# A change to a kernel

A Trainium2 kernel in raw Bass. Each change is traced through the code before it is run; then its result is given, and at the end why.

## The inputs

From the reference program:

~~~python
kernel_name = 'mk_hybrid_d1_jaxref_r4_8a3b77'
~~~

The reference program's inputs, by name, type and shape:

~~~text
L0_attn_a_x: float32 [8, 1024, 256]
L0_attn_a_Wq: float32 [256, 256]
L0_attn_a_Wk: float32 [256, 256]
L0_attn_a_Wv: float32 [256, 256]
L0_attn_a_Wo: float32 [256, 256]
L0_attn_b_maa_x: float32 [256]
L0_attn_b_maa_w: float32 [256]
L0_attn_b_maa_k: float32 [256]
L0_attn_b_maa_v: float32 [256]
L0_attn_b_maa_r: float32 [256]
L0_attn_b_maa_g: float32 [256]
L0_attn_b_maa_w1: float32 [256, 160]
L0_attn_b_maa_w2: float32 [5, 32, 256]
L0_attn_b_Wr: float32 [256, 256]
L0_attn_b_Wk: float32 [256, 256]
L0_attn_b_Wv: float32 [256, 256]
L0_attn_b_Wo: float32 [256, 256]
L0_attn_b_gate_w1: float32 [256, 64]
L0_attn_b_gate_w2: float32 [64, 256]
L0_attn_b_time_decay: float32 [256]
L0_attn_b_decay_w1: float32 [256, 64]
L0_attn_b_decay_w2: float32 [64, 256]
L0_attn_b_u: float32 [4, 64]
L0_attn_b_ln_g: float32 [256]
L0_attn_b_ln_b: float32 [256]
L0_ffn_w_gate: int32 [768, 256]
L0_ffn_w_up: int32 [768, 256]
L0_ffn_w_down: int32 [256, 768]
~~~

## The kernel

This version passes the check below. Parts that the changes do not touch are left out, as marked.

~~~python
import concourse.bass as bass
from concourse import mybir
from contextlib import ExitStack
NB, T, D = 8, 1024, 256
NT = T // 128
HALF = 512
NC = D // 128
NH, DH = 16, 16
HG = 4
NG = NH // HG
HID = 768
NM = HID // 128
DMIX, NMIX = 32, 5
DLOW = 64
WH = 64
NEG = -1.0e38
RING = 6
# ... lines 18 to 23 stand in the diff
    return [(j, f) for j in range(NT) for f in (0, 1) if 128 * j < HALF * (f + 1)]
def max_pieces():
    out = []
    for i in range(NT):
# ... lines 28 to 32 left out
DIAG_UNITS = [len(UNITS) * g + u for g in range(NG) for u, (j, f) in enumerate(UNITS) if 128 * j >= HALF * f]
# ... lines 34 to 48 left out
def psum_plan():
    p = []
    def add(b, kind, ns, who):
        p.extend(((b, kind, i), who) for i in ns)
    def ffn(b, k):
# ... lines 54 to 60 left out
        if k == 1:
            if b + 1 < NB:
                add(b + 1, "ln0", (0, 1), "act")
            add(b, "ln2", (0, 1), "act")
        elif b + 1 < NB:
# ... lines 66 to 72 left out
    for b in range(NB):
        nxt = b + 1 if b + 1 < NB else None
        def ahead(kind, ns, who):
            if nxt is not None:
                add(nxt, kind, ns, who)
        for t in range(NSC + DELAY):
            if t < NSC:
                add(b, "max", (t,), "dve")
            if t in V_AT:
                add(b, "v", (2 + V_AT.index(t),), "act")
# ... lines 83 to 86 left out
        add(b, "o", range(3), "dve")
        add(b, "ln1", (0, 1), "dve")
        add(b, "o", (3,), "dve")
        ffn(b, 1)
# ... lines 91 to 99 stand in the diff
        add(b, "gateh", (0, 1), "act")
        ahead("qk", (2, 3), "dve")
        add(b, "mix", range(12, 16), "dve")
        add(b, "w", range(4), "act")
        add(b, "r", range(4), "act")
        add(b, "mix", range(16, 20), "dve")
# ... lines 106 to 115 left out
        ahead("qk", (4, 5), "dve")
        add(b, "zt", (0, 1), "act")
        add(b, "ob", (0, 1), "dve")
        ahead("qk", (6, 7), "dve")
# ... lines 120 to 126 left out
NTH = {key: n for n, (key, _) in enumerate(PLAN)}
_seen = {"act": 0, "dve": 0}
RANK = []
for _, _who in PLAN:
    _seen[_who] += 1
    RANK.append(_seen[_who])
def build(nc, x_in, w_at, cs, b_vec, b_mat, ffn_w, consts, out):
# ... lines 134 to 137 left out
    with ctx:
        def sb(name, shape, dt=f32):
            return ctx.enter_context(nc.sbuf_tensor(name, shape, dt))
        sems = []
        def sem(name):
            s = ctx.enter_context(nc.semaphore(name))
            sems.append(s)
            return s
        xres = sb("xres", [128, NT, D])
        xT = sb("xT", [128, NC, 1 + T])
        attn = sb("attn", [128, NT, HG, 128])
        xn = attn[:, :, :, :].rearrange("p i g t -> p i (g t)")[:, :, 0:D]
        spare = attn[:, :, :, :].rearrange("p i g t -> p i (g t)")[:, :, D:2 * D]
        rope = sb("rope", [128, 2, T])
        wqkv = sb("wqkv", [128, NC, 3 * D])
        wo = sb("wo", [128, NG, D])
        wgu = sb("wgu", [128, NC, 2 * HID], f32r)
        wd = sb("wd", [128, NM, D], f32r)
        wide_row = sb("wide_row", [128, 128])
# ... lines 157 to 163 stand in the diff
        vec = sb("vec", [128, 8, NC])
        ident = sb("ident", [128, 128])
        identb = sb("identb", [128, 128], bf16)
        causal = sb("causal", [128, 128], bf16)
        sumT = sb("sumT", [128, 2, HALF])
        recip = sb("recip", [128, 2, HALF // 32])
        lmask = sb("lmask", [128, LEVELS, 64], i32)
        dmask = sb("dmask", [128, 128], i32)
        half_neg = sb("half_neg", [128, 8])
        stats = sb("stats", [128, NT, 6])
        mv = sb("mv", [128, NT, 2])
        rstd = sb("rstd", [128, NT])
        mxp = sb("mxp", [128, 2, HG, 12])
        augf = sb("augf", [128, HG * NT])
        aug = sb("aug", [128, 3, HG, NT], bf16)
        augT = sb("augT", [96, 2, 128], bf16)
        stats0 = sb("stats0", [128, NT, 6])
        mv0 = sb("mv0", [128, NT, 2])
        rstd0 = sb("rstd0", [128, NT])
        gst = sb("gst", [128, 8, 6])
        gmv = sb("gmv", [128, 2, 8, 2])
        grs = sb("grs", [128, 2, 8])
        ARENA_AT = -(-nc.sbuf_base // 32) * 32
        ARENA = 125 * 256
        arena = sb("arena", [128, ARENA])
        def region(first, n, dt=f32):
            assert first + n <= ARENA
            a = arena[:, first:first + n]
            return a if dt == f32 else a.bitcast(dt)
        def rounded(name, first, shape):
            assert first + shape[1] * shape[2] <= ARENA
            return nc.alloc_sbuf_tensor_at(name, shape, f32r, offset=ARENA_AT + 4 * first)
        def ct(a):
            return a.rearrange("p (c t) -> p c t", c=NC)
        HIGH = 16384
        LAST = ARENA - 2048
        x0T = ct(region(LAST, 2048))
        qst = region(0, 8192, bf16).rearrange("p (h t) -> p h t", h=NH)
        kst = region(8192, 8192, bf16).rearrange("p (h t) -> p h t", h=NH)
        pt = region(HIGH, 6144).rearrange("p (u h t) -> p u h t", u=3, h=HG)
        vp = region(HIGH + 6144, 4096).rearrange("p (i h d) -> p i h d", i=NT, h=NH)
        rden = region(HIGH + 10240, 1024).rearrange("p (f t) -> p f t", f=2)
        xh = rounded("xh", HIGH, [128, NC, T])
        xl = rounded("xl", HIGH + 2048, [128, NC, T])
        turn = region(HIGH + 4096, 512 * TURNS).rearrange("p (r t) -> p r t", r=TURNS)
        hh = rounded("hh", HIGH + 4096 + 512 * TURNS, [128, SLOTS, HALF])
        hl = rounded("hl", HIGH + 4096 + 512 * (TURNS + SLOTS), [128, SLOTS, HALF])
        assert HIGH + 4096 + 512 * (TURNS + 2 * SLOTS) <= LAST
        xx = ct(region(0, 2048))
# ... lines 213 to 218 stand in the diff
        ku = ct(region(11264, 2048))
        tot = ct(region(13312, 2048))
        turned_half = [region(15360 + 512 * k, 512).rearrange("p (a n) -> p a n", a=2) for k in (0, 1)]
        xf = region(HIGH, 4096).rearrange("p (b c t) -> p b c t", b=2, c=NC)
        A = region(HIGH, 4096).rearrange("p (c n h t) -> p c n h t", c=NC, n=NT, h=2)
        qd = region(HIGH + 4096, 4096).rearrange("p (c h t) -> p c h t", c=NC, h=2)
        gt = region(HIGH + 8192, 2048).rearrange("p (i n) -> p i n", i=NT)
        vt = region(HIGH + 10240, 2048).rearrange("p (i n) -> p i n", i=NT)
        spl = [region(at, 3072, bf16).rearrange("p (k s t) -> p k s t", k=4, s=3) for at in (HIGH + 8192, 12288)]
        S = region(HIGH + 12288, 1024).rearrange("p (c n j) -> p c n j", c=NC, n=NT)
        assert HIGH + 13312 <= LAST
        zT = xT[:, :, 1:1 + T]
        ta = [spare[:, 2 * k:2 * k + 2, :] for k in range(4)]
        parts = nc.dram_tensor("parts", (2, 2, 3, DH, NH // 2, T), bf16).ap()
        ones_dram = nc.dram_tensor("ones_dram", (3, NH, T), bf16).ap()
        PB = [ctx.enter_context(nc.psum_tensor(f"PB{i}", [128, 512], f32)) for i in range(8)]
        s_w = sem("weights_loaded")
        s_cast = sem("weights_cast")
        s_zero = sem("consts_zeroed")
# ... lines 238 to 241 left out
        filled = sem("psum_filled")
# ... lines 243 to 258 left out
        parts_out = [[sem(f"parts_out{m}_{k}") for k in range(4)] for m in (0, 1)]
# ... lines 260 to 267 left out
        attn_normed = sem("attn_normed")
        tanh_done = [sem("tanh_done1"), sem("tanh_done3")]
        x_high = [sem("x_high1"), sem("x_high3")]
        h_high = [sem("h_high1"), sem("h_high3")]
# ... lines 272 to 277 stand in the diff
        a_zeroed = sem("a_zeroed")
        ku_done = sem("ku_done")
        tot_done = sem("tot_done")
        q_updated = sem("q_updated")
# ... lines 282 to 295 left out
        def wait_filled(eng, b, kind, i):
            eng.wait_ge(filled, NTH[b, kind, i] + 1)
        def wait_emptied(eng, b, kind, i):
            n = NTH[b, kind, i]
            eng.wait_ge(emptied[PLAN[n][1]], RANK[n])
# ... lines 301 to 304 left out
        NW = 2 * NC * HID + NM * D
        WF_AT, WR_AT, ONES_AT = 20 * 1024, 10 * 1024, 26 * 1024
        FLAG_AT = WF_AT - 1
        wf = arena[:, WF_AT:WF_AT + NW]
# ... lines 309 to 314 stand in the diff
            def _(sp):
                def load(dst, src):
# ... lines 317 to 323 stand in the diff
                load(rope[:, 1, :], cs[1])
# ... lines 325 to 333 stand in the diff
                load(low2[DLOW:128, 1, :], b_mat[9])
                load(vec[:, :, :], b_vec[0].rearrange("p (k c) -> p k c", c=NC))
                for k in range(2):
                    load(lng[:, k, :], b_vec[1 + k].partition_broadcast(128))
                load(ident[:, :], consts[0][:, 0:128])
                load(arena[:, 8192:8320], consts[0][:, 128:256])
                load(lmask[:, :, :], consts[1][:, 0:448].rearrange("p (l t) -> p l t", l=LEVELS))
                load(dmask[:, :], consts[1][:, 448:576])
                ai = arena[:, :].bitcast(i32)
# ... lines 343 to 349 stand in the diff
                sp.dma_start(wgu[:, :, HID:2 * HID].bitcast(f32), up).then_inc(s_raw, 16)
                sp.dma_start(wd[:, :, :].bitcast(f32), down).then_inc(s_raw, 16)
                sp.wait_ge(s_split, 5)
# ... lines 353 to 374 stand in the diff
                dve.wait_ge(s_split, 2)
                dve.tensor_tensor(arena[:, 0:NW], wf, wr[:, 0, :].bitcast(f32), ALU.subtract).then_inc(s_split, 1)
                dve.wait_ge(s_split, 3)
                dve.tensor_scalar(arena[:, 0:NW], arena[:, 0:NW], 0.0, None, ALU.not_equal).then_inc(s_split, 1)
                dve.wait_ge(s_split, 4)
                dve.reduce_max(arena[:, FLAG_AT:FLAG_AT + 1], arena[:, 0:NW], axis=AX.X).then_inc(s_split, 1)
                dve.wait_ge(s_flag, 16)
                dve.reduce_max(arena[0:1, WR_AT - 1:WR_AT], wide_row[0:1, :], axis=AX.X).then_inc(s_split, 1)
                dve.wait_ge(s_split, 6)
                dve.tensor_copy(wide_flag[0:1, :], arena[0:1, WR_AT - 1:WR_AT])
                dve.tensor_copy(causal[:, :], arena[:, 8192:8320])
                dve.tensor_copy(identb[:, :], ident[:, :]).then_inc(s_cast, 1)
        def stack_loads(sp, p, m):
            heads = slice(8 * m, 8 * m + 8)
            for k in range(4):
                sp.wait_ge(parts_out[m][k], 48 * (p + 1))
            for run, (first, n) in enumerate(RUNS):
                for blk in range(first, first + n):
                    sp.dma_start(qst[DH * blk:DH * blk + DH, heads, :],
                                 parts[m, 0, run, :, :, :]).then_inc(stacked[m], 16)
            for first, n in RUNS:
                sp.dma_start(kst[DH * first:DH * (first + n), heads, :],
                             parts[m, 1, 0:n, :, :, :].rearrange("s d h t -> (s d) h t")).then_inc(stacked[m], 16)
            if m:
                sp.dma_start(kst[AUG:AUG + 3, :, :], ones_dram).then_inc(ones_loaded, 16)
# ... lines 400 to 403 left out
        with nc.Block() as block:
            @block.sync
            def _(sp):
                def rows(a, b, f):
                    return a[b, HALF * f:HALF * f + HALF, :].rearrange("(i p) c -> p i c", p=128)
                def x0_in(p):
                    for f in (0, 1):
                        sp.dma_start(x0[:, 4 * f:4 * f + 4, :], rows(x_in, p, f)).then_inc(x0_loaded[f], 16)
                def x_in_again(b):
                    for f in (0, 1):
                        if b:
                            sp.wait_ge(stored[f], 16 * b)
                        sp.dma_start(xres[:, 4 * f:4 * f + 4, :], rows(x_in, b, f)).then_inc(x_loaded[f], 16)
                def parts_store(p, es):
                    for e in es:
                        m, f, q = unit(e)
                        sp.wait_ge(lo_done, 8 * p + e + 1)
                        for s in range(3):
                            sp.dma_start(parts[m, q, s, :, :, HALF * f:HALF * f + HALF].rearrange("d h t -> h d t"),
# ... lines 423 to 425 left out
                stack_loads(sp, 0, 0)
                parts_store(0, range(4, 8))
                stack_loads(sp, 0, 1)
                for b in range(NB):
                    x_in_again(b)
                    for g in range(NG):
                        wait_emptied(sp, b, "aug", g)
                        for r in range(3):
                            sp.dma_start(qst[AUG + r:AUG + r + 1, HG * g:HG * g + HG, :],
                                         augT[32 * r:32 * r + 32, g % 2, :]).then_inc(aug_loaded[g], 16)
# ... lines 436 to 441 stand in the diff
                        stack_loads(sp, b + 1, 0)
                        parts_store(b + 1, range(4, 8))
                        stack_loads(sp, b + 1, 1)
                    for f in (0, 1):
                        sp.wait_ge(resid[3], 4 * b + 2 * f + 2)
                        sp.dma_start(rows(out, b, f), xres[:, 4 * f:4 * f + 4, :]).then_inc(stored[f], 16)
                for f in (0, 1):
                    sp.wait_ge(stored[f], 16 * NB)
            @block.gpsimd
            def _(pool):
# ... lines 452 to 460 left out
                for b in range(NB):
                    ahead = b + 1 < NB
# ... lines 463 to 489 left out
                    def h_low_part(k, s, e):
                        pool.wait_ge(h_high[s], 2 * NM * b + e + 1)
                        pool.tensor_tensor(hl[:, e % SLOTS, :], turn[:, e % TURNS, :], hh[:, e % SLOTS, :].bitcast(f32),
                                           ALU.subtract).then_inc(h_low[s], 1)
                    for e in range(2 * NM):
                        h_low_part(1, 0, e)
                        if e == 1 and ahead:
                            ln_scale(0, b + 1, 0)
                        if e == 9:
                            ln_scale(2, b, 0)
                    ln_scale(2, b, 1)
                    pool.memset(qd[0:64, :, 1, :], 0.0).then_inc(qd_zeroed, 1)
# ... lines 502 to 513 stand in the diff
                    for l in range(LEVELS):
                        if l:
                            pool.wait_ge(tot_done, LEVELS * b + l)
                        dst = tot[:, :, at_:at_ + n]
                        s2 = src.rearrange("p c (n a) -> p c n a", a=2)
# ... lines 519 to 533 left out
                    for n in range(4):
# ... lines 535 to 546 left out
                        pool.tensor_tensor(z, z, lng[:, 1:2, :].broadcast_to([128, 2, D]), ALU.add).then_inc(gn_chain, 1)
# ... lines 548 to 554 left out
            def _(act):
                def x0T_copy(p, f):
                    for n in (2 * f, 2 * f + 1):
                        wait_filled(act, p, "ln0", n)
                        act.activation(x0T[:, n % 2, HALF * f:HALF * f + HALF], bank(p, "ln0", n)[:, :],
                                       ACT.Copy).then_inc(act_emptied, 1)
                def high(p, e):
                    act.wait_ge(roped, 8 * p + e + 1)
                    act.activation(halves(spl[e // 4][:, e % 4, 0, :]), ta[e % 4], ACT.Copy).then_inc(hi_done, 1)
                def mid(p, e):
                    act.wait_ge(rem_done, 8 * p + e + 1)
                    act.activation(halves(spl[e // 4][:, e % 4, 1, :]), ta[e % 4], ACT.Copy).then_inc(mid_done, 1)
# ... lines 567 to 575 left out
                for b in range(NB):
                    ahead = b + 1 < NB
# ... lines 578 to 582 left out
                    for n in range(4):
                        wait_filled(act, b, "v", n)
                        act.activation(vp[:, 2 * n:2 * n + 2, :, 0:DH],
                                       bank(b, "v", n)[:, :].rearrange("p (i h d) -> p i h d", i=2, h=NH),
                                       ACT.Copy).then_inc(act_emptied, 1)
                    def pv_out(g):
                        act.wait_ge(pv_units, (NG * b + g + 1) * len(UNITS))
                        for f in (0, 1):
                            act.activation(attn[:, 4 * f:4 * f + 4, g, :],
                                           PB[6 + f][:, :].rearrange("p (i t) -> p i t", i=4),
                                           ACT.Copy).then_inc(pv_copied, 1)
# ... lines 594 to 605 left out
                    def xT_copy(ns):
                        for n in ns:
                            f, c = n // 2, n % 2
                            wait_filled(act, b, "ln2", n)
                            act.activation(xT[:, c, 1 + HALF * f:1 + HALF * f + HALF], bank(b, "ln2", n)[:, :],
                                           ACT.Copy).then_inc(act_emptied, 1)
                    def ffn(k, s):
                        def x_parts(ns):
                            for n in ns:
                                f, c = n // 2, n % 2
                                wait_filled(act, b, f"ln{k}", n)
                                act.activation(xh[:, c, HALF * f:HALF * f + HALF], bank(b, f"ln{k}", n)[:, :],
                                               ACT.Copy).then_inc(x_high[s], 1)
                        def h_part(e):
# ... lines 620 to 622 left out
                            act.activation(hh[:, e % SLOTS, :], turn[:, e % TURNS, :], ACT.Copy).then_inc(h_high[s], 1)
# ... lines 624 to 636 left out
                    if ahead:
                        x0T_copy(b + 1, 0)
                    xT_copy((0, 1))
                    def lora_out(ns):
                        for n in ns:
                            l, f = n % 2, n // 2
# ... lines 643 to 648 stand in the diff
                        high(b + 1, 0)
                        high(b + 1, 1)
                    lora_out((2, 3))
                    if ahead:
# ... lines 653 to 659 left out
                    hidden_out("dech", 64)
                    if ahead:
                        x0T_copy(b + 1, 1)
                    hidden_out("gateh", 0)
                    if ahead:
                        high(b + 1, 2)
                        high(b + 1, 3)
                    for n in range(4):
                        c, f = n % 2, n // 2
                        w = wdec[:, c, HALF * f:HALF * f + HALF]
                        wait_filled(act, b, "w", n)
                        act.activation(w, bank(b, "w", n)[:, :], ACT.Exp, bias=vec[:, 6, c:c + 1]).then_inc(decay_exp, 1)
                        act.wait_ge(decay_exp, 4 * b + n + 1)
                        act.activation(w, w, ACT.Exp, scale=-1.0).then_inc(act_emptied, 1)
                    act.wait_ge(qd_zeroed, 2 * b + 2)
                    for n in range(4):
                        c, f = n % 2, n // 2
                        wait_filled(act, b, "r", n)
                        act.activation(qd[0:64, c, 0, HALF * f:HALF * f + HALF], bank(b, "r", n)[0:64, :], ACT.Copy)
                        act.activation(qd[64:128, c, 1, HALF * f:HALF * f + HALF], bank(b, "r", n)[64:128, :],
                                       ACT.Copy).then_inc(act_emptied, 1)
                    if ahead:
                        mid(b + 1, 2)
                        mid(b + 1, 3)
                    for n in range(4):
                        c, f = n % 2, n // 2
                        wait_filled(act, b, "k", n)
                        act.activation(kk[:, c, HALF * f:HALF * f + HALF], bank(b, "k", n)[:, :],
                                       ACT.Copy).then_inc(act_emptied, 1)
                    if ahead:
                        for k in range(4):
                            act.wait_ge(parts_out[0][k], 48 * (b + 2))
                    for n in range(4):
                        wait_filled(act, b, "vb", n)
                        act.activation(vt[:, 2 * n:2 * n + 2, :], bank(b, "vb", n)[:, :].rearrange("p (i n) -> p i n", i=2),
                                       ACT.Copy).then_inc(act_emptied, 1)
                    for n in range(4):
                        wait_filled(act, b, "g", n)
                        act.activation(gt[:, 2 * n:2 * n + 2, :], bank(b, "g", n)[:, :].rearrange("p (i n) -> p i n", i=2),
                                       ACT.Copy).then_inc(act_emptied, 1)
                    for n in range(4):
                        wait_filled(act, b, "kt", n)
                        act.activation(kn[:, n // 2, 4 * (n % 2):4 * (n % 2) + 4, :],
                                       bank(b, "kt", n)[:, :].rearrange("p (n i) -> p n i", n=4),
                                       ACT.Copy).then_inc(act_emptied, 1)
                    for n in range(4):
                        f, c = n // 2, n % 2
                        wait_filled(act, b, "zt", n)
                        act.activation(zT[:, c, HALF * f:HALF * f + HALF], bank(b, "zt", n)[:, :],
                                       ACT.Copy).then_inc(act_emptied, 1)
                        if ahead and n % 2:
# ... lines 711 to 716 left out
            def _(dve):
# ... lines 718 to 723 left out
                def ln_norm(k, b, f, src, dst, v_, r_):
                    dve.wait_ge(ln_aggr[k], 8 * b + 4 * f + 4)
                    dve.wait_ge(ln_rstd[k], 2 * b + f + 1)
                    for i in range(4 * f, 4 * f + 4):
                        dve.tensor_scalar(dst[:, i, :], src[:, i, :], v_[:, i, 0:1], r_[:, i:i + 1],
                                          ALU.subtract, ALU.mult).then_inc(ln_out[k], 1)
# ... lines 730 to 736 left out
                def rotary(p, e):
                    f = e // 2 % 2
                    ps = halves(bank(p, "qk", e)[:, :])
                    cos, sin = (halves(rope[:, r, HALF * f:HALF * f + HALF]) for r in (0, 1))
                    main, turned = ta[e % 4], turned_half[e % 2]
                    if e >= 4:
                        dve.wait_ge(lo_done, 8 * p + e - 3)
                    if e >= 2:
                        dve.wait_ge(roped, 8 * p + e - 1)
                    wait_filled(dve, p, "qk", e)
                    dve.stream_shuffle(turned, ps, ROTATE).then_inc(rot_chain, 1)
                    dve.tensor_tensor(main, ps, cos, ALU.mult).then_inc(dve_emptied, 1)
                    dve.wait_ge(rot_chain, 16 * p + 2 * e + 1)
                    dve.tensor_tensor(turned, turned, sin, ALU.mult).then_inc(rot_chain, 1)
                    wait_emptied(dve, p, "qk", e)
                    dve.wait_ge(rot_chain, 16 * p + 2 * e + 2)
                    dve.tensor_tensor(main, main, turned, ALU.add).then_inc(roped, 1)
                def remainder(p, e):
                    dve.wait_ge(hi_done, 8 * p + e + 1)
                    dve.tensor_tensor(ta[e % 4], ta[e % 4], halves(spl[e // 4][:, e % 4, 0, :]),
                                      ALU.subtract).then_inc(rem_done, 1)
                def low(p, e):
                    dve.wait_ge(mid_done, 8 * p + e + 1)
                    dve.tensor_tensor(halves(spl[e // 4][:, e % 4, 2, :]), ta[e % 4], halves(spl[e // 4][:, e % 4, 1, :]),
                                      ALU.subtract).then_inc(lo_done, 1)
                def pair(what, p, e):
                    what(p, e)
                    what(p, e + 1)
# ... lines 765 to 767 left out
                for e in (0, 2, 4, 6):
                    pair(rotary, 0, e)
                    pair(remainder, 0, e)
                    pair(low, 0, e)
                for b in range(NB):
                    ahead = b + 1 < NB
# ... lines 774 to 821 left out
                    for g in range(NG):
# ... lines 823 to 835 left out
                        dve.scalar_tensor_tensor(out=af, in0=mg[:, :, 0:8], scalar=-1.0, in1=aug[:, 0, :, :],
                                                 op0=ALU.mult, op1=ALU.subtract).then_inc(aug_chain, 1)
# ... lines 838 to 840 left out
                        dve.tensor_tensor(af, af, aug[:, 1, :, :], ALU.subtract).then_inc(aug_chain, 1)
# ... lines 842 to 847 left out
                    def x_low(k, s, ns):
                        for n in ns:
                            f, c = n // 2, n % 2
                            cols = slice(HALF * f, HALF * f + HALF)
                            dve.wait_ge(x_high[s], 4 * b + n + 1)
                            dve.tensor_tensor(xl[:, c, cols], bank(b, f"ln{k}", n)[:, :], xh[:, c, cols].bitcast(f32),
                                              ALU.subtract).then_inc(dve_emptied, 1)
# ... lines 855 to 873 left out
                    def ffn(k, s):
                        for e in range(2 * NM):
                            if e == 2:
                                x_low(k, s, (2, 3))
                                if k == 1 and ahead:
# ... lines 879 to 885 left out
                            if e == 4 and k == 1 and ahead:
# ... lines 887 to 889 left out
                    def differences(n):
                        f, c = n // 2, n % 2
                        cols = slice(HALF * f, HALF * f + HALF)
                        now = xT[:, c, 1 + HALF * f:1 + HALF * f + HALF]
                        wait_emptied(dve, b, "ln2", n)
                        dve.tensor_tensor(xx[:, c, cols], xT[:, c, cols], now, ALU.subtract).then_inc(xx_done, 1)
                        dve.wait_ge(xx_done, 4 * b + n + 1)
                        dve.scalar_tensor_tensor(out=xxx[:, c, cols], in0=xx[:, c, cols], scalar=vec[:, 0, c:c + 1],
                                                 in1=now, op0=ALU.mult, op1=ALU.add).then_inc(xxx_done, 1)
                    def mixed(n):
                        mi, f, c = n // 4, n // 2 % 2, n % 2
                        cols = slice(HALF * f, HALF * f + HALF)
                        if mi == 2:
                            wait_filled(dve, b, "dech", 1)
                        if mi == 3:
                            wait_filled(dve, b, "gateh", 1)
                        if mi == 4:
                            wait_filled(dve, b, "r", 3)
                        wait_filled(dve, b, "mix", n)
                        fi = MIX_ORDER[mi]
                        dve.scalar_tensor_tensor(out=xf[:, mi % 2, c, cols], in0=bank(b, "mix", n)[:, :],
                                                 scalar=vec[:, 1 + fi, c:c + 1], in1=xx[:, c, cols],
                                                 op0=ALU.add, op1=ALU.mult).then_inc(dve_emptied, 1)
                    differences(0)
                    differences(1)
                    down(1, 2)
# ... lines 916 to 927 stand in the diff
                                x0_means(b + 1, 1)
                            if n == 3:
                                pair(low, b + 1, 0)
                            if n == 7:
                                x0_norm(b + 1, 1)
                            if n == 11:
                                pair(rotary, b + 1, 2)
                            if n == 15:
                                pair(remainder, b + 1, 2)
                    if ahead:
                        pair(low, b + 1, 2)
# ... lines 939 to 949 left out
                    for l in range(LEVELS):
                        m = 1 << l
                        tm = wdec if l == 0 else tot[:, :, 1024 - 1024 // (m // 2):1024 - 1024 // m]
                        for c in range(NC):
# ... lines 954 to 964 left out
                            for h in (0, 1):
                                p = slice(64 * h, 64 * h + 64)
# ... lines 967 to 985 left out
                    for n in range(4):
# ... lines 987 to 997 left out
                        dve.tensor_tensor(z.rearrange("p i (h j) -> p i h j", j=WH),
                                          bank(b, "y", n)[:, :].rearrange("p (i h j) -> p i h j", i=2, j=WH),
                                          gmv[:, n % 2, :, 0:1].rearrange("p (i h) a -> p i h a", i=2).broadcast_to([128, 2, 4, WH]),
                                          ALU.subtract).then_inc(dve_emptied, 1)
                        wait_emptied(dve, b, "y", n)
                        dve.tensor_tensor(z, z, lng[:, 0:1, :].broadcast_to([128, 2, D]), ALU.mult).then_inc(gn_lng, 1)
                    if ahead:
                        pair(rotary, b + 1, 4)
                    for n in range(4):
                        if n == 2 and ahead:
                            pair(rotary, b + 1, 6)
                        if n == 3:
                            if ahead:
                                pair(remainder, b + 1, 6)
                            x_low(3, 1, (0, 1))
                        residual("ob", n, 2)
                        if n == 0 and ahead:
                            pair(remainder, b + 1, 4)
                        if n == 1 and ahead:
                            pair(low, b + 1, 4)
                        if n % 2:
                            ln_half(3, n // 2)
                    if ahead:
                        pair(low, b + 1, 6)
# ... lines 1022 to 1025 left out
            def _(pe):
# ... lines 1027 to 1029 left out
                def transposes(b, kind, src, need, each, ns):
                    for n in ns:
# ... lines 1032 to 1038 left out
                        last.then_inc(filled, 1)
                def transpose_x0(p, f):
                    transposes(p, "ln0", spare, ln_out[0], 1, (2 * f, 2 * f + 1))
                def qk_item(p, e):
# ... lines 1043 to 1045 left out
                    w0 = D * q + 128 * m
# ... lines 1047 to 1049 left out
                    last.then_inc(filled, 1)
                def v_item(p, n):
                    wait_bank(pe, p, "v", n)
                    for a in (0, 1):
                        i = 2 * n + a
                        for c in range(NC):
                            last = mm(bank(p, "v", n)[:, D * a:D * a + D], x0T[:, c, 128 * i:128 * i + 128],
                                      wqkv[:, c, 2 * D:3 * D], start=(c == 0), stop=(c == NC - 1))
                    last.then_inc(filled, 1)
# ... lines 1059 to 1066 left out
                for b in range(NB):
                    ahead = b + 1 < NB
                    def transpose_x(k, ns):
                        transposes(b, f"ln{k}", xn, ln_out[k], 1, ns)
                    def max_item(g, k):
# ... lines 1072 to 1080 left out
                        last.then_inc(filled, 1)
                    def score_item(g, k):
# ... lines 1083 to 1088 left out
                        mm(ps[:, 0:n], kst[0:AUG + 3, h, 128 * j:128 * j + 128], qst[0:AUG + 3, h, t0:t0 + n],
                           start=True, stop=True).then_inc(filled, 1)
                    def pv(g, u):
# ... lines 1092 to 1096 left out
                        if t0 == 128 * j:
                            pe.wait_ge(masked, len(DIAG_UNITS) * b + DIAG_UNITS.index(U) + 1)
# ... lines 1099 to 1104 left out
                    for t in range(NSC + DELAY):
# ... lines 1106 to 1109 left out
                        if t in V_AT:
                            v_item(b, 2 + V_AT.index(t))
                        if NPC <= t < NSC + NPC and t % NPC == AUG_AT:
# ... lines 1113 to 1115 left out
                            pe.transpose(bank(b, "aug", g)[0:96, 0:64].bitcast(bf16),
                                         aug[:, :, :, :].rearrange("p r h i -> p (r h i)"), identb[:, :]).then_inc(filled, 1)
# ... lines 1118 to 1130 left out
                    def out_proj(n, a, gs):
                        for g in gs:
                            last = mm(bank(b, "o", n)[:, D * a:D * a + D], attn[:, 2 * n + a, g, :], wo[:, g, :],
# ... lines 1134 to 1139 left out
                    for n in range(4):
                        pe.wait_ge(attn_normed, 8 * b + 2 * NG - 1 + n // 2)
                        out_proj(n, 0, (NG - 1,))
                        out_proj(n, 1, range(NG)).then_inc(filled, 1)
                        if n == 2:
                            transpose_x(1, (0, 1))
                    def ffn(k, s, general):
                        def gate_up(e, r):
                            f, m = e // NM, e % NM
                            rows = slice(HID * r + 128 * m, HID * r + 128 * m + 128)
                            cols = slice(HALF * f, HALF * f + HALF)
                            wait_bank(pe, b, f"gu{k}", 2 * e + r)
                            for c in range(NC):
                                for x in (xh, xl):
                                    w, v = wgu[:, c, rows], x[:, c, cols]
# ... lines 1155 to 1158 left out
                            last.then_inc(filled, 1)
                        def down(n, a, ms):
# ... lines 1161 to 1164 left out
                            t = slice(128 * (2 * n + a) - HALF * f, 128 * (2 * n + a) - HALF * f + 128)
                            for m in ms:
                                for h in (hh, hl):
# ... lines 1168 to 1170 left out
                                    last = mm(bank(b, f"dn{k}", n)[:, D * a:D * a + D], v, w,
                                              start=(m == 0 and h is hh), stop=(m == NM - 1 and h is hl))
                            return last
                        for e in range(2 * NM):
# ... lines 1175 to 1178 left out
                            if e == NM + DOWN_AT // 2:
                                for n in (0, 1):
                                    down(n, 0, range(NM))
                                    down(n, 1, range(NM)).then_inc(filled, 1)
# ... lines 1183 to 1186 left out
                        if k == 1:
                            if ahead:
                                transpose_x0(b + 1, 0)
                            transpose_x(2, (0, 1))
                        elif ahead:
                            v_item(b + 1, 0)
                            v_item(b + 1, 1)
                        for n in (2, 3):
                            down(n, 0, (NM - 1,))
                            down(n, 1, range(NM)).then_inc(filled, 1)
                    with pe.If_ne(wide, 0):
                        ffn(1, 0, True)
                    with pe.Else():
                        ffn(1, 0, False)
                    def mix_item(n):
# ... lines 1202 to 1211 stand in the diff
                    def lora_item(n):
                        l, f = n % 2, n // 2
                        pe.wait_ge(xxx_done, 4 * b + 2 * f + 2)
                        wait_bank(pe, b, "lora", n)
                        for c in range(NC):
                            last = mm(bank(b, "lora", n)[:, :], mw1[:, c, 32 * l:32 * l + 128],
                                      xxx[:, c, HALF * f:HALF * f + HALF], start=(c == 0), stop=(c == NC - 1))
# ... lines 1219 to 1225 stand in the diff
                                          xf[:, slot, c, HALF * f:HALF * f + HALF], start=(c == 0), stop=(c == NC - 1))
                            last.then_inc(filled, 1)
                    def channel_major(kind, w0, slot, n0):
                        for n in range(4):
                            co, f = n % 2, n // 2
                            pe.wait_ge(mix_added, 20 * b + 4 * n0 + 2 * f + 2)
# ... lines 1232 to 1235 left out
                            last.then_inc(filled, 1)
                    def qk_ahead(es):
                        if ahead:
                            for e in es:
                                qk_item(b + 1, e)
                    lora_item(0)
# ... lines 1242 to 1251 stand in the diff
                    mix_items(8, 4)
                    hidden("gateh", 0, 0, 1, 1)
                    qk_ahead((2, 3))
                    mix_items(12, 4)
                    for n in range(4):
# ... lines 1257 to 1259 left out
                        mm(bank(b, "w", n)[:, :], low2[:, 1, 128 * co:128 * co + 128],
                           th[:, HALF * f:HALF * f + HALF], start=True, stop=True).then_inc(filled, 1)
                    channel_major("r", 0, 0, 2)
                    mix_items(16, 4)
                    channel_major("k", D, 1, 3)
                    for n in range(4):
                        pe.wait_ge(mix_added, 20 * b + 16 + 2 * (n // 2) + 2)
                        wait_bank(pe, b, "vb", n)
                        for a in (0, 1):
                            i = 2 * n + a
                            for c in range(NC):
                                last = mm(bank(b, "vb", n)[:, D * a:D * a + D], xf[:, 0, c, 128 * i:128 * i + 128],
                                          bm[:, c, 2 * D:3 * D], start=(c == 0), stop=(c == NC - 1))
                        last.then_inc(filled, 1)
                    def gate_item(n):
                        wait_bank(pe, b, "g", n)
                        for a in (0, 1):
                            last = mm(bank(b, "g", n)[:, D * a:D * a + D], th[:, 128 * (2 * n + a):128 * (2 * n + a) + 128],
                                      low2[:, 0, :], start=True, stop=True)
                        last.then_inc(filled, 1)
                    wait_emptied(pe, b, "r", 3)
                    for n in range(8):
# ... lines 1282 to 1289 left out
                        last.then_inc(filled, 1)
                    for l in range(LEVELS):
                        m = 1 << l
                        for c in range(NC):
                            for q in (0, 1):
# ... lines 1295 to 1304 left out
                                last.then_inc(filled, 1)
                        if l < 4:
                            gate_item(l)
                    for n in range(4):
# ... lines 1309 to 1315 left out
                        last.then_inc(filled, 1)
                    for n in KV_ORDER:
# ... lines 1318 to 1326 left out
                        last.then_inc(filled, 1)
                    wait_emptied(pe, b, "level", LEVELS * 4 - 1)
                    pe.wait_ge(q_updated, 4 * LEVELS * (b + 1))
                    for n in range(4):
                        wait_bank(pe, b, "y", n)
                        pe.wait_ge(s_chain, 14 * b + 2 * (2 * n + 1))
                        for a in (0, 1):
                            ch = 2 * n + a
                            for hd in range(4):
                                c, h = hd // 2, hd % 2
                                o = bank(b, "y", n)[:, D * a + WH * hd:D * a + WH * hd + WH]
# ... lines 1338 to 1340 left out
                        last.then_inc(filled, 1)
                    for f in (0, 1):
                        qk_ahead((4 + 2 * f, 5 + 2 * f))
                        pe.wait_ge(gn_chain, 12 * b + 6 * f + 6)
                        for c in range(NC):
# ... lines 1346 to 1350 left out
                            last.then_inc(filled, 1)
                        wait_emptied(pe, b, "zt", 2 * f + 1)
                        for n in (2 * f, 2 * f + 1):
                            wait_bank(pe, b, "ob", n)
                            for a in (0, 1):
                                i = 2 * n + a
                                for c in range(NC):
                                    last = mm(bank(b, "ob", n)[:, D * a:D * a + D], zT[:, c, 128 * i:128 * i + 128],
                                              bm[:, c, 3 * D:4 * D], start=(c == 0), stop=(c == NC - 1))
                            last.then_inc(filled, 1)
# ... lines 1361 to 1366 left out
def kernel(**inputs):
# ... lines 1368 to 1373 left out
    for name, w in (("wq", wq), ("wk", wk), ("wv", g["L0_attn_a_Wv"]), ("wo", g["L0_attn_a_Wo"])):
        arrays[name] = w.T
# ... lines 1376 to 1380 left out
    for name in ("w_gate", "w_up", "w_down"):
        arrays["f_" + name] = g["L0_ffn_" + name].T
    inv = (np.float32(1.0) / np.float32(10000.0) ** (np.arange(0, DH, 2, dtype=np.float32) / np.float32(DH))).astype(np.float32)
    ang = (np.arange(T, dtype=np.float32)[:, None] * inv[None, :]).astype(np.float32)
    cos = np.concatenate([np.cos(ang)] * 2, 1).T
    sin = np.concatenate([-np.sin(ang), np.sin(ang)], 1).T
# ... lines 1387 to 1399 left out
    out = nc.dram_tensor("out", (NB, T, D), mybir.dt.float32, kind="ExternalOutput").ap()
# ... lines 1401 to 1405 left out
~~~

## The check

Each version is built for the chip and then run in the instruction-level simulator with its race detector on. The run must end, and the outputs must be finite and agree with the reference within bounds. A version can fail by a data race, a semaphore race, a deadlock, NaN or inf, wrong values, a read of memory that it has not written, or a refusal by the build. The simulator fills memory that was never written with NaN and refuses most reads of bytes that still belong to an earlier tile.

## Change 1, to the kernel above

~~~diff
--- before.py
+++ after.py
@@ -18,6 +18,7 @@
 RUNS = [(0, 3), (3, 2), (5, 1)]
 AUG = DH * 6
 MIX_ORDER = [0, 4, 3, 1, 2]
+MIX_AT = [0, 1, 4, 5, 2, 3, 6, 7] + list(range(8, 4 * NMIX))
 LEVELS = 7
 ROTATE = [16 * (i // 16) + (i + 8) % 16 for i in range(32)]
 def score_units():
@@ -91,9 +92,8 @@
         add(b, "lora", (0, 1), "act")
         ahead("qk", (0, 1), "dve")
         add(b, "ln2", (2, 3), "act")
-        add(b, "mix", (0, 1), "dve")
         add(b, "lora", (2, 3), "act")
-        add(b, "mix", range(2, 8), "dve")
+        add(b, "mix", MIX_AT[:8], "dve")
         add(b, "dech", (0, 1), "act")
         ahead("ln0", (2, 3), "act")
         add(b, "mix", range(8, 12), "dve")
@@ -157,7 +157,7 @@
         wide_flag = sb("wide_flag", [128, 1], i32)
         bm = sb("bm", [128, NC, 4 * D])
         mw1 = sb("mw1", [128, NC, NMIX * DMIX])
-        mw2 = sb("mw2", [128, NMIX, D])
+        mw2 = sb("mw2", [96, NMIX, D], f32r)
         low1 = sb("low1", [128, NC, 2 * DLOW])
         low2 = sb("low2", [128, 2, D])
         lng = sb("lng", [128, 2, D])
@@ -213,6 +213,9 @@
         xxx, kn = ct(region(2048, 2048)), region(2048, 2048).rearrange("p (c n i) -> p c n i", c=NC, n=NT)
         lora = ct(region(4096, 2048))
         th = region(6144, 1024)
+        lora_hi = rounded("lora_hi", 7168, [128, NC, T])
+        lora_lo = rounded("lora_lo", HIGH + 11264, [128, NC, T])
+        mix_in = [rounded(f"mix_in{fi}", at, [96, 1, T]) for fi, at in enumerate((11264, 12288, 13312, 14336, 4096))]
         wdec = ct(region(7168, 2048))
         kk = ct(region(9216, 2048))
         x0 = region(9216, 2048).rearrange("p (i n) -> p i n", i=NT)
@@ -272,6 +275,9 @@
         h_low = [sem("h_low1"), sem("h_low3")]
         xx_done = sem("xx_done")
         xxx_done = sem("xxx_done")
+        lora_high = sem("lora_high")
+        lora_low = sem("lora_low")
+        mix_ready = [[sem(f"mix_ready{f}_{mi}") for mi in range(NMIX)] for f in (0, 1)]
         mix_added = sem("mix_added")
         decay_exp = sem("decay_exp")
         qd_zeroed = sem("qd_zeroed")
@@ -309,6 +315,7 @@
         gate, up = (wf[:, NC * HID * r:NC * HID * (r + 1)].rearrange("p (c n) -> p c n", c=NC) for r in (0, 1))
         down = wf[:, 2 * NC * HID:].rearrange("p (m n) -> p m n", m=NM)
         wr = rounded("wr", WR_AT, [128, 1, NW])
+        w2 = arena[0:96, 5120:5120 + NMIX * D].rearrange("p (f n) -> p f n", f=NMIX)
         ones = arena[96:99, ONES_AT:ONES_AT + 512].bitcast(bf16).rearrange("p (a n) -> p a n", a=1).broadcast_to([3, NH, T])
         with nc.Block() as block:
             @block.sync
@@ -317,7 +324,7 @@
                     sp.dma_start(dst, src).then_inc(s_w, 16)
                 for k, w in enumerate(w_at[0:3]):
                     load(wqkv[:, :, D * k:D * k + D], w.rearrange("(c p) n -> p c n", p=128))
-                sp.wait_ge(s_zero, 7)
+                sp.wait_ge(s_zero, 6)
                 for h in range(NH):
                     load(wo[32 * (h % HG):32 * (h % HG) + DH, h // HG, :], w_at[3][DH * h:DH * h + DH, :])
                 load(rope[:, 0, :], cs[0])
@@ -325,9 +332,8 @@
                 for k in range(4):
                     load(bm[:, :, D * k:D * k + D], b_mat[k].rearrange("(c p) n -> p c n", p=128))
                 load(mw1[:, :, :], b_mat[4].rearrange("(c p) n -> p c n", p=128))
-                for f in range(NMIX):
-                    r = 32 * f if f < 4 else 96
-                    load(mw2[r:r + 32, f, :], b_mat[5][f, :, :])
+                for r in (0, 32, 64):
+                    load(w2[r:r + 32, :, :], b_mat[5].rearrange("f r n -> r f n"))
                 load(low1[:, :, 0:DLOW], b_mat[6].rearrange("(c p) n -> p c n", p=128))
                 load(low1[:, :, DLOW:2 * DLOW], b_mat[8].rearrange("(c p) n -> p c n", p=128))
                 load(low2[0:DLOW, 0, :], b_mat[7])
@@ -343,7 +349,7 @@
                 load(ai[:, 0:1536].rearrange("p (c n) -> p c n", c=NC), ffn_w[0].rearrange("(c p) n -> p c n", p=128))
                 load(ai[:, 1536:3072].rearrange("p (c n) -> p c n", c=NC), ffn_w[1].rearrange("(c p) n -> p c n", p=128))
                 load(ai[:, 3072:4608].rearrange("p (m n) -> p m n", m=NM), ffn_w[2].rearrange("(m p) n -> p m n", p=128))
-                sp.wait_ge(s_zero, 8)
+                sp.wait_ge(s_zero, 7)
                 sp.dma_start(ones_dram, ones).then_inc(s_ones, 16)
                 sp.wait_ge(s_split, 1)
                 sp.dma_start(wgu[:, :, 0:HID].bitcast(f32), gate).then_inc(s_raw, 16)
@@ -353,22 +359,24 @@
                 sp.dma_start(wide_row[0:1, :], arena[:, FLAG_AT:FLAG_AT + 1]).then_inc(s_flag, 16)
                 sp.wait_ge(s_raw, 48)
                 sp.wait_ge(s_ones, 16)
-            NLOAD = 3 + NH + 2 + 4 + 1 + NMIX + 4 + 1 + 2 + 4 + 3
+            NLOAD = 3 + NH + 2 + 4 + 1 + 3 + 4 + 1 + 2 + 4 + 3
             @block.gpsimd
             def _(pool):
                 pool.memset(wo[:, :, :], 0.0).then_inc(s_zero, 1)
-                pool.memset(mw2[:, :, :], 0.0).then_inc(s_zero, 1)
                 pool.memset(low2[:, :, :], 0.0).then_inc(s_zero, 1)
                 pool.memset(half_neg[:, :], -0.5).then_inc(s_zero, 1)
                 pool.memset(xT[:, :, 0:1], 0.0).then_inc(s_zero, 1)
                 pool.memset(arena[:, 10000:10001], 0.0).then_inc(s_zero, 1)
                 pool.memset(augf[:, :], 0.0).then_inc(s_zero, 1)
-                pool.wait_ge(s_zero, 7)
+                pool.wait_ge(s_zero, 6)
                 pool.memset(arena[96:99, ONES_AT:ONES_AT + 512].bitcast(bf16), 1.0).then_inc(s_zero, 1)
             @block.vector
             def _(dve):
                 dve.wait_ge(s_w, 16 * NLOAD)
                 ai = arena[:, :].bitcast(i32)
+                dve.tensor_copy(mw2[:, :, :], w2).then_inc(s_cast, 1)
+                dve.wait_ge(s_cast, 1)
+                dve.tensor_tensor(mw2[64:96, :, :], w2[64:96, :, :], mw2[64:96, :, :].bitcast(f32), ALU.subtract)
                 dve.tensor_copy(wf, ai[:, 0:NW]).then_inc(s_split, 1)
                 dve.wait_ge(s_split, 1)
                 dve.tensor_copy(wr[:, 0, :], wf).then_inc(s_split, 1)
@@ -436,6 +444,15 @@
                     if b + 1 < NB:
                         wait_filled(sp, b, "o", 0)
                         x0_in(b + 1)
+                    for f in (0, 1):
+                        cols = slice(HALF * f, HALF * f + HALF)
+                        sp.wait_ge(lora_low, 4 * b + 2 * f + 2)
+                        for mi, fi in enumerate(MIX_ORDER):
+                            l, r = (0, 32 * fi) if fi < 4 else (1, 96)
+                            for k, part in enumerate((lora_hi, lora_lo, lora_hi)):
+                                sp.dma_start(mix_in[fi][32 * k:32 * k + 32, 0, cols],
+                                             part[r:r + 32, l, cols]).then_inc(mix_ready[f][mi], 16)
+                    if b + 1 < NB:
                         parts_store(b + 1, range(4))
                         wait_filled(sp, b, "kv", KV_ORDER[-1])
                         sp.wait_ge(s_chain, 14 * (b + 1))
@@ -502,12 +519,12 @@
                     pool.wait_ge(qd_zeroed, 2 * b + 1)
                     pool.memset(qd[64:128, :, 0, :], 0.0).then_inc(qd_zeroed, 1)
                     pool.wait_ge(qd_zeroed, 2 * b + 2)
-                    for n in range(4 * NMIX):
+                    for j, n in enumerate(MIX_AT):
                         c, f = n % 2, n // 2 % 2
                         wait_emptied(pool, b, "mix", n)
                         a = xf[:, n // 4 % 2, c, HALF * f:HALF * f + HALF]
                         pool.tensor_tensor(a, a, xT[:, c, 1 + HALF * f:1 + HALF * f + HALF], ALU.add).then_inc(mix_added, 1)
-                        if ahead and n == 3:
+                        if ahead and j == 3:
                             ln_scale(0, b + 1, 1)
                     wait_emptied(pool, b, "w", 3)
                     src, at_, n = wdec, 0, 512
@@ -643,6 +660,12 @@
                             wait_filled(act, b, "lora", n)
                             act.activation(lora[:, l, HALF * f:HALF * f + HALF], bank(b, "lora", n)[:, :],
                                            ACT.Tanh).then_inc(act_emptied, 1)
+                        for n in ns:
+                            l, f = n % 2, n // 2
+                            p = slice(96 * l, 128)
+                            wait_emptied(act, b, "lora", n)
+                            act.activation(lora_hi[p, l, HALF * f:HALF * f + HALF], lora[p, l, HALF * f:HALF * f + HALF],
+                                           ACT.Copy).then_inc(lora_high, 1)
                     lora_out((0, 1))
                     xT_copy((2, 3))
                     if ahead:
@@ -916,12 +939,24 @@
                     down(1, 3)
                     ln_means(2, b, 1, stats, mv)
                     ln_norm(2, b, 1, xres, xn, mv, rstd)
+                    def lora_low_part(n):
+                        l, f = n % 2, n // 2
+                        p, cols = slice(96 * l, 128), slice(HALF * f, HALF * f + HALF)
+                        dve.wait_ge(lora_high, 4 * b + n + 1)
+                        dve.tensor_tensor(lora_lo[p, l, cols], lora[p, l, cols], lora_hi[p, l, cols].bitcast(f32),
+                                          ALU.subtract).then_inc(lora_low, 1)
+                    lora_low_part(0)
+                    lora_low_part(1)
                     if ahead:
-                        pair(rotary, b + 1, 0)
+                        rotary(b + 1, 0)
                     differences(2)
                     differences(3)
-                    for n in range(4 * NMIX):
-                        mixed(n)
+                    if ahead:
+                        rotary(b + 1, 1)
+                    lora_low_part(2)
+                    lora_low_part(3)
+                    for n, k in enumerate(MIX_AT):
+                        mixed(k)
                         if ahead:
                             if n == 1:
                                 pair(remainder, b + 1, 0)
@@ -1202,10 +1237,10 @@
                         mi, q = n // 4, n % 4
                         f, co = q // 2, q % 2
                         fi = MIX_ORDER[mi]
-                        wait_emptied(pe, b, "lora", 2 * f + 1)
+                        pe.wait_ge(mix_ready[f][mi], 48 * (b + 1))
                         wait_bank(pe, b, "mix", n)
                         mm(bank(b, "mix", n)[:, :], mw2[:, fi, 128 * co:128 * co + 128],
-                           lora[:, fi // 4, HALF * f:HALF * f + HALF], start=True, stop=True).then_inc(filled, 1)
+                           mix_in[fi][:, 0, HALF * f:HALF * f + HALF], start=True, stop=True).then_inc(filled, 1)
                     def mix_items(first, n):
                         for q in range(first, first + n):
                             mix_item(q)
@@ -1219,7 +1254,7 @@
                         last.then_inc(filled, 1)
                     def hidden(kind, r, w0, slot, n0):
                         for f in (0, 1):
-                            pe.wait_ge(mix_added, 20 * b + 4 * n0 + 2 * f + 2)
+                            pe.wait_ge(mix_added, 20 * b + MIX_AT.index(4 * n0 + 2 * f + 1) + 1)
                             wait_bank(pe, b, kind, f)
                             for c in range(NC):
                                 last = mm(bank(b, kind, f)[r:r + 64, :], low1[:, c, w0:w0 + DLOW],
@@ -1242,10 +1277,10 @@
                     lora_item(1)
                     qk_ahead((0, 1))
                     transpose_x(2, (2, 3))
-                    mix_items(0, 2)
                     lora_item(2)
                     lora_item(3)
-                    mix_items(2, 6)
+                    for n in MIX_AT[:8]:
+                        mix_item(n)
                     hidden("dech", 64, DLOW, 0, 0)
                     if ahead:
                         transpose_x0(b + 1, 1)
~~~

### Trace

1. Hunks in order.
- `MIX_AT` is added, and `PLAN` reorders `mix` and `lora(2,3)`.
- `mw2` becomes f32r [96,5,256].
- New arena views are `lora_hi` at 7168, `lora_lo` at HIGH+11264, and `mix_in` at 11264, 12288, 13312, 14336 and 4096.
- New semaphores are `lora_high`, `lora_low` and ten `mix_ready`.
- `w2` staging sits at 5120. The `s_zero` thresholds drop by one and `NLOAD` changes.
- DVE splits `w2` into `mw2`.
- SP gains 30 DMAs per block.
- Pool, DVE and PE follow `MIX_AT`; ACT writes `lora_hi`; DVE writes `lora_lo`; `rotary(b+1,1)` moves; the `hidden` wait changes.

2. Setup. Six memsets remain before the ones memset (wo, low2, half_neg, xT, arena, augf), so 6 and 7 are right. Five mw2 loads become three, and `NLOAD` says 3. `w2` occupies 5120..6400. NW = 2*2*768+6*256 = 4608, so the integer weights end at 4608, causal starts at 8192, wr at 10240 and wf at 20480: no overlap. Every row of `w2` is loaded. The second `mw2` write waits `s_cast >= 1`, which the copy raises. It has no increment, but readers live in the next Block. Whether anything unseen waits on `s_cast` is not printed.

3. Arithmetic. The mw2 rows are Whi, Whi, Wlo; the mix_in rows are hi, lo, hi. The sum is Whi*hi + Whi*lo + Wlo*hi, with K=96 on both sides. For fi<4 the source is l=0, row 32*fi. For fi=4 it is l=1, row 96, and `mw1[:, :, 32:160]` puts feature 4 on rows 96..127. ACT and DVE write partitions 96..127 for l=1, so every row read is written. The f32r operands are produced by rounding writes and copied by DMA between equal dtypes; that is legal from SP.

4. Does the reordered plan agree with the engines? PE issues lora 0,1, qk 0,1, ln2 2,3, lora 2,3, then mix 0,1,4,5,2,3,6,7. The plan matches. The DVE empties qk 0, qk 1, then mix in `MIX_AT` order, matching RANK. ACT order is unchanged, and the new `lora_high` copies do not raise `act_emptied`.

5. Can the moved `rotary(b+1,1)` deadlock? ACT runs `xT_copy((2,3))` before `high(b+1,1)`, so `differences(3)` gets ln2 3, then rotary 1 runs, then ACT reaches `lora_out((2,3))` and `lora_low_part(2)` proceeds. SP then issues f=1. `parts_store(b+1, range(4))` comes after those DMAs and needs later work. No cycle shows in the printed lines.

6. `hidden` counts: dech f=0 needs mix 1 at index 1, giving 2; f=1 needs mix 3 at index 5, giving 6. gateh needs mix 5 at index 3, giving 4, and mix 7 at index 7, giving 8. Pool adds in the same order. Mix 8 reuses xf slot 0 only after dech 1 is filled. This is consistent.

7. `mix_ready[f][mi]`: three DMAs of 16 give 48 per block, and PE waits `48 * (b + 1)`, the full total: 48 at b=0, 240 at b=4, 384 at b=7. Next-block increments need that block's `lora_low`, later than this block's PE reads.

8. `mix_in[4]` at 4096..5120 lies on `lora[:,0,:]`. Its half f is written after `lora_low >= 4b+2f+2`, by which time ACT and DVE have read that half. Closed by that SP wait.

9. `mix_in` 1..3 (12288..15360) lie on spl[1]. SP passed `parts_out` waits in `stack_loads` for those stores. The kst readers finish before `o` and ffn. ku and tot: Pool writes tot after its loop has waited `mix` 19 emptied, so PE has read mix_in[2]. ku's writer is omitted.

10. `lora_lo` is 27648..29696. vt is 26624..28672, and vt n=2 starts at 27648. Its `vb` item waits `mix_added` 20b+20, which implies all mix matmuls and all `mix_ready`. That also covers mi=4. hl is released because DVE `down(1,3)` precedes `lora_low_part`, its bank having been filled by PE. spl[0] ends at 27648, adjacent only.

11. `lora_hi` is 7168..9216, exactly `wdec = ct(region(7168, 2048))`. Who writes wdec, and after which DMA reads? ACT does `act.activation(w, bank(b, "w", n)[:, :], ACT.Exp, ...)` after `wait_filled(act, b, "w", n)`. PE issues `w` after `mix_items(12, 4)`, so it has waited `mix_ready[f][0..3]`. `MIX_ORDER` is [0,4,3,1,2], so mi=4 is fi=2. Its DMAs read `lora_hi[64:96, 0, cols]` and raise `mix_ready[f][4]`. PE waits on that semaphore only at `mix_items(16, 4)`, printed after the `w` loop and `channel_major("r", ...)`.

12. Does another edge cover the mi=4 reads? ACT's earlier waits are lora, ln2, x0T, hidden, `roped`, `rem_done` and similar; none is raised by these DMAs. ACT's later wait on `parts_out` comes after kk, and that is another DMA's semaphore. Pool's mix 16..19 adds come later. Lines 1257 to 1259 are omitted; the PE prelude to `w` precedes the diff's new names and is not in the diff, so it cannot name `mix_ready`. The Trainium skill's DMA page says completion is not FIFO per issuing engine, and only the full semaphore count shows that a transfer is done. For f=1, mi=4 is even the last group issued, so completion of mi=3 could not imply it.

13. Concretely at b=0: ACT n=0 writes words 7168..7680 on all partitions, and the DMA for f=0, fi=2 reads partitions 64..95 of the same words. n=2 repeats this at 7680..8192 for f=1. For n=2, f=1, the read and the write are unordered. In practice the DMA was issued long before, so values would likely survive, but a detector based on ordering reports the pair.

14. Weighing: arithmetic, counts, plan order and the other overlays hold. The one hole is the wdec write against the fi=2 DMA reads of `lora_hi`, met in the first block on every schedule as an unordered pair. The forecast is a data race there; the remaining doubt is whether the detector reports a pair that timing keeps apart.

Verdict before the run: it fails with a data race (chance of passing: 29 in 100).

### Result

The version was refused by the build.

~~~text
ValueError: only gpsimd can initiate dmas that cast (dtypes that differ, or float32r to float32r), but attempted to cast in_=AP(tensor=SBTensorHandle(name='lora_hi_53', shape=VecI64([128, 2, 1024]), dtype=dt.float32r, base_partition=0, manual_sbuf_range=(129568, 137760), manual_base_name='lora_hi', donated_from=None), offset=0, ap=[[2048, 32], [1, 512]], const_val=None, runtime_checks=(), dep_tracking_offset=None) to out=AP(tensor=SBTensorHandle(name='mix_in0_55', shape=VecI64([96, 1, 1024]), dtype=dt.float32r, base_partition=0, manual_sbuf_range=(145952, 150048), manual_base_name='mix_in0', donated_from=None), offset=0, ap=[[1024, 32], [1, 512]], const_val=None, runtime_checks=(), dep_tracking_offset=None)
  line 1436, in kernel: build(nc, d["in_x"], [d["in_" + k] for k in ("wq", "wk", "wv", "wo")], [d["in_cos"], d["in_sin"]],
  line 413, in build: @block.sync
  line 453, in _: sp.dma_start(mix_in[fi][32 * k:32 * k + 32, 0, cols],
~~~

## Trying a fix

The message names `lora_hi` as input and `mix_in0` as output, both `float32r`, at the `sp.dma_start` from `part` into `mix_in[fi]`. A float32r destination counts as a cast even from a float32r source, and only gpsimd may issue a casting DMA. The change set this off with its three SP copies per feature, through the `rounded` views; `lora_lo` is copied by the same line. A repair that keeps the copies on SP must move the bits unconverted: both ends viewed as f32, as the `wgu` and `wd` loads do for their destinations. Moving the copies to gpsimd would alter their queue. Steps 11 and 12 also found an open order: ACT writes `wdec` over `lora_hi` before anything awaits `mix_ready[f][4]`. An ACT wait at each half closes it, since PE's waits before `w` name only mi 0 to 3.

~~~diff
--- before.py
+++ after.py
@@ -451,6 +451,6 @@
                             l, r = (0, 32 * fi) if fi < 4 else (1, 96)
                             for k, part in enumerate((lora_hi, lora_lo, lora_hi)):
-                                sp.dma_start(mix_in[fi][32 * k:32 * k + 32, 0, cols],
-                                             part[r:r + 32, l, cols]).then_inc(mix_ready[f][mi], 16)
+                                sp.dma_start(mix_in[fi][32 * k:32 * k + 32, 0, cols].bitcast(f32),
+                                             part[r:r + 32, l, cols].bitcast(f32)).then_inc(mix_ready[f][mi], 16)
                     if b + 1 < NB:
                         parts_store(b + 1, range(4))
@@ -692,4 +692,5 @@
                         w = wdec[:, c, HALF * f:HALF * f + HALF]
                         wait_filled(act, b, "w", n)
+                        act.wait_ge(mix_ready[f][NMIX - 1], 48 * (b + 1))
                         act.activation(w, bank(b, "w", n)[:, :], ACT.Exp, bias=vec[:, 6, c:c + 1]).then_inc(decay_exp, 1)
                         act.wait_ge(decay_exp, 4 * b + n + 1)
~~~

With f32 on both ends the DMA is a plain copy of already rounded words, which SP may issue. The ACT wait of 48 per block puts the fi=2 reads before the `wdec` write; SP issues those copies after `lora_low` alone, so no cycle appears. The next block's increments follow ACT's own `lora_high`. The remaining risk is an overlay whose writer is left out, such as `S` over `lora_lo` or `ku` over `mix_in`, or an unseen numeric bound. A pass is more likely than not. Chance of passing: 77 in 100.

The patched version passed the check.

The run confirms that both hunks together pass; the patched version was not run on a chip. The f32 views cure the refusal. The race was never reported without the ACT wait, so that hunk is not proven by a run. Its repeats at n=1 and n=3 add no order. The forecast's "after `lora_low` alone" is false: SP also passes earlier waits, such as `wait_filled(sp, b, "o", 0)` when `b + 1 < NB`.

## Why change 1 failed

The Trainium skill's page on DMA gives the rule: a float32r source is read as float32, so a float32r destination always casts, and a cast needs the GpSimd queue. Before the change PE read `lora` in place, so no such DMA existed. The bits carried now were already written as `f32r` by ACT's `ACT.Copy` and DVE's `ALU.subtract`, and PE still reads `mix_in` under its `f32r` name.

On a chip. The build refuses this version, so no program exists and nothing reaches a chip.

The trace in hindsight. Step 3 went wrong. It says the operands are "copied by DMA between equal dtypes; that is legal from SP". It assumed that equal dtypes mean no cast and did not check the float32r rule for the issuing engine. The printed code gave the hint: the older SP loads into `wgu` and `wd` are bitcast, as in `sp.dma_start(wgu[:, :, HID:2 * HID].bitcast(f32), up)`. The new DMA had no bitcast. Step 14 rests on this when it calls the `wdec` write "the one hole"; the refused DMA was another.

Step 10 listed `vt` over `lora_lo` but left out `S`, which starts at HIGH + 12288, words 28672 to 29696, and also lies on `lora_lo`. The writer of `S` is not printed.

Steps 11 to 13 name a second fault, ACT's `wdec` writes against the fi=2 reads of `lora_hi`. The printed waits support it for f=1, where mi=4 is the last group issued, and the words recount correctly, but no run showed it, because the build stopped first. In the patched version `act.wait_ge(mix_ready[f][NMIX - 1], 48 * (b + 1))` stands inside the `w` loop, before each write.

To carry over. When a change adds a DMA on SP or ACT, check that it does not cast: dtypes that differ are a cast, and so is float32r to float32r, and only gpsimd may initiate one. Where bits already rounded to float32r only have to be moved, viewing both ends as float32 makes the DMA a plain copy.
